# A change to a kernel

A Trainium2 kernel in raw Bass. Each change is traced through the code before it is run; then its result is given, and at the end why.

## The inputs

The reference program's inputs, by name, type and shape:

~~~text
L0_attn_x: float32 [8, 256, 128]
L0_attn_w_qkv: float32 [384, 128]
L0_attn_w_out: float32 [128, 128]
L0_ffn_router_w: float32 [128, 8]
L0_ffn_w_in: float32 [8, 128, 128]
L0_ffn_b_in: float32 [8, 128]
L0_ffn_w_out: float32 [8, 128, 128]
L0_ffn_b_out: float32 [8, 128]
~~~

## The kernel

This version passes the check below. Parts that the changes do not touch are left out, as marked.

~~~python
import concourse.bass as bass
from concourse import mybir
from contextlib import ExitStack
F32 = mybir.dt.float32
F32R = mybir.dt.float32r
BF16 = mybir.dt.bfloat16
ALU = mybir.AluOpType
ACT = mybir.ActivationFunctionType
X_AXIS = mybir.AxisListType.X
P = 128
B = 8
T = 256
E = 128
H = 16
D = E // H
NX = 8
PARTS = 3
PRODUCTS = ((0, 1), (0, 0), (0, 2), (1, 0), (1, 1), (2, 0))
ROWS = len(PRODUCTS) * D
KROWS = ROWS + PARTS
GB = 32
PAIRS = H // 2
QUADS = H // 4
TILES = B * T // P
CH = 512
CT = CH // P
NCH = B * T // CH
VW = 32
SCALE = 1.0 / float(D) ** 0.5
EPS = 1e-5
LOAD_WARM_UP = 8
WARM_UP = 30
MASKED = -(2.0 ** 100)
TWO_BF16_ONES = 1.0019378662109375
STACKS = 4
TURN_MAX, VALUES, S2, PV = 8, 12, 11, 15
COPY_O, TURN_O, TURN_ATTN, PROJECT_OUT, TURN_X1, LOGITS = 22, 23, 25, 26, 30, 31
PROJECT_QK = -14
LAST_S1, LAST_S2 = 8 * B - 1, 8 * B - 1 + S2
SCORE_JOBS = {0: (False, 0), 1: (True, 0), 2: (True, 2), 4: (False, 4), 5: (True, 4), 6: (True, 6)}
JOBS = 2 * len(SCORE_JOBS)
def batch_at(slot, offset):
    b, r = divmod(slot - offset, 8)
    return b if r == 0 and 0 <= b < B else None
def pair_at(slot):
    n = slot - S2
    return divmod(n, PAIRS) if 0 <= n < B * PAIRS else None
def quad_at(slot):
    n, r = divmod(slot - PV, 2)
    return divmod(n, QUADS) if r == 0 and 0 <= n < B * QUADS else None
def jobs_at(slot):
    b, r = divmod(slot, 8)
    if b >= B or r not in SCORE_JOBS:
        return None
    second, pair = SCORE_JOBS[r]
    return b, second, pair, b * JOBS + 2 * list(SCORE_JOBS).index(r)
def attention_moe(nc, x_t, x, wqkv_t, wout_t, router_w, w_in, b_in_t, w_out, b_out, out):
    scratch = nc.dram_tensor("scratch", [2, 2, ROWS, 2, PAIRS * T], BF16, kind="Internal").ap()
    with ExitStack() as ctx:
        def sb(name, shape, dt=F32):
            return ctx.enter_context(nc.sbuf_tensor(name, shape, dt))
        def sem(name):
            return ctx.enter_context(nc.semaphore(name))
        score_bank = [ctx.enter_context(nc.psum_tensor(f"score_bank{i}", [P, 512], F32)) for i in range(3)]
        st = ctx.enter_context(nc.psum_tensor("st", [P, 2, 512], F32))
        o_bank = ctx.enter_context(nc.psum_tensor("o_bank", [P, 512], F32))
        misc = [ctx.enter_context(nc.psum_tensor(f"misc{i}", [P, 512], F32)) for i in range(2)]
        hid_bank = [score_bank[0][:, :], score_bank[1][:, :]]
        y_bank = [score_bank[2][:, :], st[:, 0, :], st[:, 1, :], o_bank[:, :]]
        gate_bank, bias_bank = misc
        ident = sb("ident", [P, P])
        ident_bf = sb("ident_bf", [P, P], BF16)
        minus_bf = sb("minus_bf", [P, P], BF16)
        edges = sb("edges", [P, 3, 64], BF16)
        idle_rows = sb("idle_rows", [P, CH], BF16)
        half_power = sb("half_power", [P, CT])
        wqkv_sb = sb("wqkv_sb", [P, 3 * E])
        wout_sb = sb("wout_sb", [P, E])
        router_sb = sb("router_sb", [P, NX])
        b_in_sb = sb("b_in_sb", [P, NX])
        b_out_rows = sb("b_out_rows", [PARTS * GB, E])
        b_out_rest = sb("b_out_rest", [PARTS * GB, E])
        b_out_part = sb("b_out_part", [PARTS * GB, E], BF16)
        b_out_stack = sb("b_out_stack", [PARTS * GB, E], BF16)
        w_in_sb = sb("w_in_sb", [P, NX, P])
        w_in_hi = sb("w_in_hi", [P, NX, P], F32R)
# ... lines 87 to 89 left out
        x_sb = sb("x_rows", [P, TILES, E])
        parts = [sb(f"parts{i}", [P, PARTS, 2, T], BF16) for i in range(2)]
        qs = [sb(f"qs{i}", [P, PAIRS, T], BF16) for i in range(STACKS)]
        ks = [sb(f"ks{i}", [P, PAIRS, T], BF16) for i in range(STACKS)]
        v_sb = [sb(f"v{i}", [P, 2, H, VW]) for i in range(2)]
        max_parts = [sb(f"max_parts{i}", [P, 2, 2, PARTS, PAIRS]) for i in range(2)]
        max_t = sb("max_t", [2 * PARTS * PAIRS, T], BF16)
        probs = [sb(f"probs{g}", [P, 3, 4, P]) for g in range(QUADS)]
        o_t = sb("o_t", [P, 2, T])
        inv_sum = sb("inv_sum", [P, 2, H])
# ... lines 100 to 115 left out
        gate_rest = sb("gate_rest", [P, CT, NX])
        gate_parts = sb("gate_parts", [P, CT, PARTS, GB], BF16)
        gate_t = sb("gate_t", [PARTS * GB, CH], BF16)
        hid = [sb(f"hid{i}", [P, CH]) for i in range(2)]
        stats2 = sb("stats2", [P, CT, 6])
# ... lines 121 to 135 left out
        scratch_written = [sem(f"scratch_written{i}") for i in range(2)]
        stacked = [sem(f"stacked{i}") for i in range(STACKS)]
        max_stacked = [sem(f"max_stacked{i}") for i in range(STACKS)]
        v_padded = sem("v_padded")
        scores_ready, maxima = sem("scores_ready"), sem("maxima")
        max_rested, max_split = sem("max_rested"), sem("max_split")
        max_turned, max_copied = sem("max_turned"), sem("max_copied")
        st_ready, exp_done, masked, pv_done = sem("st_ready"), sem("exp_done"), sem("masked"), sem("pv_done")
        o_copied, o_turned, sums_inverted, normed = sem("o_copied"), sem("o_turned"), sem("sums_inverted"), sem("normed")
# ... lines 145 to 161 left out
        EARLY, LATE = slice(0, TILES // 2), slice(TILES // 2, TILES)
        def upper_half(ap):
            return ap.bitcast(BF16)[:, :, :, :, 1::2]
        def stacks_in(b):
            return b // STACKS + (b % STACKS > 0)
        def projection_bank(b):
            return misc[1] if b == 1 else misc[0]
        @block.sync
        def _(sp):
            def copies(b, operand, part):
                places = [c for c, product in enumerate(PRODUCTS) if product[operand] == part]
                step = places[1] - places[0]
                at = scratch.offset + ((b % 2 * 2 + operand) * len(PRODUCTS) + places[0]) * E * T
                sp.dma_start(bass.AP(scratch.tensor, at, [[T, P], [step * E * T, len(places)], [1, T]]),
                             parts[b % 2][:, part, operand, :].unsqueeze(1).to_broadcast([P, len(places), T])).then_inc(scratch_written[b % 2], 16)
            def write_parts(b):
                if b >= 2:
                    if b == 2:
                        sp.wait_ge(first_stacked[0], 64)
                        sp.wait_ge(first_stacked[1], 64)
                    else:
                        sp.wait_ge(stacked[(b - 2) % STACKS], 64 * stacks_in(b - 2))
                sp.wait_ge(part_top, b + 1)
                copies(b, 0, 0)
                copies(b, 1, 0)
                sp.wait_ge(part_mid, b + 1)
                copies(b, 0, 1)
                copies(b, 1, 1)
                sp.wait_ge(part_low, b + 1)
                q_at, k_at = PRODUCTS.index((2, 0)), len(PRODUCTS) + PRODUCTS.index((0, 2))
                at = scratch.offset + (b % 2 * 2 * len(PRODUCTS) + q_at) * E * T
                sp.dma_start(bass.AP(scratch.tensor, at, [[T, P], [(k_at - q_at) * E * T, 2], [1, T]]),
                             parts[b % 2][:, 2, :, :]).then_inc(scratch_written[b % 2], 16)
            def stack_first_q(half):
                pairs = slice(half * PAIRS // 2, (half + 1) * PAIRS // 2)
                for r in range(2):
                    sp.dma_start(qs[0][64 * r:64 * r + ROWS, pairs, :],
                                 scratch[0, 0, :, r, :].rearrange("a (n t) -> a n t", n=PAIRS)[:, pairs, :]).then_inc(first_stacked[half], 16)
            def load_columns(i):
                cols = slice(2 * i * T, (2 * i + 2) * T)
                sp.dma_start(x_t_sb[:, cols], x_t[:, cols]).then_inc(x_t_loaded[1 + i], 16)
            def load_rows(i):
                tiles = slice(4 * i, 4 * i + 4)
                sp.dma_start(x_sb[:, tiles, :], x.rearrange("(n p) e -> p n e", p=P)[:, tiles, :]).then_inc(x_loaded[i], 16)
            def stack(b):
                sp.wait_ge(scratch_written[b % 2], 80 * (b // 2 + 1))
                if b >= STACKS:
                    sp.wait_ge(st_ready, PAIRS * (b - STACKS + 1))
                for i, operand in enumerate((qs, ks)):
                    for r in range(2):
                        sp.dma_start(operand[b % STACKS][64 * r:64 * r + ROWS, :, :],
                                     scratch[b % 2, i, :, r, :].rearrange("a (n t) -> a n t", n=PAIRS)).then_inc(stacked[b % STACKS], 16)
            def stack_max(b):
                sp.wait_ge(max_copied, b + 1)
                for r in range(2):
                    sp.dma_start(qs[b % STACKS][64 * r + ROWS:64 * r + KROWS, :, :],
                                 max_t[r * PARTS * PAIRS:(r + 1) * PARTS * PAIRS, :]).then_inc(max_stacked[b % STACKS], 16)
            sp.dma_start(wqkv_sb[:, :], wqkv_t).then_inc(qkv_w_loaded, 16)
            sp.dma_start(x_t_sb[:, 0:T], x_t[:, 0:T]).then_inc(x_t_loaded[0], 16)
            sp.dma_start(x_t_sb[:, T:2 * T], x_t[:, T:2 * T]).then_inc(x_t_loaded[1], 16)
            load_columns(1)
            sp.wait_ge(b_out_zeroed, 1)
            for i in range(PARTS):
                sp.dma_start(b_out_rows[i * GB:i * GB + PARTS * NX, :],
                             bass.AP(b_out.tensor, b_out.offset, [[0, PARTS], [E, NX], [1, E]])).then_inc(b_out_loaded, 16)
            write_parts(0)
            sp.wait_ge(ones_ready, 1)
            sp.wait_ge(scratch_written[0], 80)
            for half in range(2):
                stack_first_q(half)
            write_parts(1)
            sp.wait_ge(ones_ready, 2)
            stack(1)
            sp.wait_ge(ones_ready, STACKS)
            for slot in range(LAST_S1 + 2):
                b = batch_at(slot, TURN_MAX)
                if b is not None:
                    stack_max(b)
                b = batch_at(slot, PROJECT_QK + 2)
                if b is not None:
                    write_parts(b)
                b = batch_at(slot, PROJECT_QK + 3)
                if b is not None:
                    stack(b)
                if slot == 9:
                    load_columns(2)
                    sp.dma_start(wout_sb[:, :], wout_t).then_inc(out_w_loaded, 16)
                    sp.dma_start(router_sb[:, :], router_w).then_inc(router_loaded, 16)
                    sp.dma_start(b_in_sb[:, :], b_in_t).then_inc(moe_w_loaded, 16)
                if slot == 25:
                    load_columns(3)
                if slot in (14, 30, 46, 54):
                    load_rows((14, 30, 46, 54).index(slot))
                if slot == 38:
                    sp.dma_start(w_in_sb[:, :, :], w_in.rearrange("e d h -> d e h")).then_inc(moe_w_loaded, 16)
                if slot == 51:
                    sp.dma_start(w_out_sb[:, :, :], w_out.rearrange("e h d -> h e d")).then_inc(moe_w_loaded, 16)
            for c in range(NCH):
                for half in range(2):
                    sp.wait_ge(y_normed, c * CT + 2 * half + 2)
                    at = c * CH + half * (CH // 2)
                    sp.dma_start(out[at:at + CH // 2, :].rearrange("(n p) e -> p n e", p=P),
                                 y_sb[:, 2 * half:2 * half + 2, :]).then_inc(stored[half], 16)
# ... lines 265 to 267 left out
        def _(pool):
# ... lines 269 to 299 left out
            def stack_b_out():
                pool.wait_ge(b_out_loaded, 16 * PARTS)
                pool.tensor_copy(b_out_part[:, :], b_out_rows[:, :]).then_inc(b_out_steps, 1)
                pool.wait_ge(b_out_steps, 1)
                pool.tensor_tensor(b_out_rest[:, :], b_out_rows[:, :], b_out_part[:, :], ALU.subtract).then_inc(b_out_steps, 1)
                pool.tensor_copy(b_out_stack[0:GB, :], b_out_rows[0:GB, :]).then_inc(b_out_steps, 1)
                pool.wait_ge(b_out_steps, 3)
                pool.tensor_copy(b_out_part[:, :], b_out_rest[:, :]).then_inc(b_out_steps, 1)
                pool.wait_ge(b_out_steps, 4)
                pool.tensor_copy(b_out_stack[GB:2 * GB, :], b_out_rest[GB:2 * GB, :]).then_inc(b_out_steps, 1)
                pool.wait_ge(b_out_steps, 5)
                pool.tensor_tensor(b_out_stack[2 * GB:3 * GB, :], b_out_rest[2 * GB:3 * GB, :], b_out_part[2 * GB:3 * GB, :],
                                   ALU.subtract).then_inc(b_out_steps, 1)
                pool.wait_ge(b_out_steps, 6)
            def split_gates(c):
                def block(a):
                    return gate_parts[:, :, :, a * NX:(a + 1) * NX]
                def thrice(ap):
                    return ap.unsqueeze(2).to_broadcast([P, CT, PARTS, NX])
                own = gate[:, c * CT:(c + 1) * CT, :]
                pool.wait_ge(gate_done, 1 + c // 2)
                if c:
                    pool.wait_ge(gate_turned, c)
                pool.tensor_copy(block(0), thrice(own)).then_inc(gate_split, 1)
                pool.wait_ge(gate_split, c * 4 + 1)
                pool.tensor_tensor(gate_rest[:, :, :], own, gate_parts[:, :, 0, 0:NX], ALU.subtract).then_inc(gate_split, 1)
                pool.wait_ge(gate_split, c * 4 + 2)
                pool.tensor_copy(block(1), thrice(gate_rest[:, :, :])).then_inc(gate_split, 1)
                pool.wait_ge(gate_split, c * 4 + 3)
                pool.tensor_tensor(block(2), thrice(gate_rest[:, :, :]), block(1), ALU.subtract).then_inc(gate_split, 1)
            def first_deviation(b):
                pool.wait_ge(moments_done, 2 * b + 2)
                if b:
                    pool.wait_ge(x1_done, 2 * b)
                pool.tensor_scalar(var_eps[:, :], moments[:, :, 1], EPS, None, ALU.add).then_inc(eps_added, 1)
                pool.wait_ge(eps_added, b + 1)
                pool.tensor_tensor(rstd[:, :], var_eps[:, :], half_power[:, 0:2], ALU.pow).then_inc(rstd_done, 1)
            def mask_probs(b, g):
                pool.wait_ge(exp_done, PAIRS * b + 2 * g + 2)
                own, other = probs[g][:, 0:3:2, :, :], probs[g][:, 1, :, :]
                pool.affine_select(out=own, in_=own, compare_op=ALU.is_ge, fill=0.0, base=0,
                                   pattern=[[0, 2], [0, 4], [1, P]], channel_multiplier=-1).then_inc(masked, 1)
                pool.affine_select(out=other, in_=other, compare_op=ALU.is_gt, fill=0.0, base=0,
                                   pattern=[[0, 4], [-1, P]], channel_multiplier=1).then_inc(masked, 1)
            stack_b_out()
            pool.wait_ge(half_ready, 1)
            for slot in range(LAST_S2 + 2):
                b = batch_at(slot, PROJECT_OUT + 1)
                if b is not None:
                    first_deviation(b)
                n = quad_at(slot + PV - S2 - 2)
                if n is not None:
                    mask_probs(*n)
            pool.wait_ge(gate_pad, 1)
            split_gates(0)
            first_deviation(B - 1)
            def second_deviation(c):
                for half in range(2):
                    two = slice(2 * half, 2 * half + 2)
                    pool.wait_ge(moments2_done, c * CT + 2 * half + 2)
                    pool.tensor_scalar(var2[:, two], moments2[:, two, 1], EPS, None, ALU.add).then_inc(eps2_added, 1)
                    pool.wait_ge(eps2_added, c * 2 + half + 1)
                    pool.tensor_tensor(rstd2[:, two], var2[:, two], half_power[:, two], ALU.pow).then_inc(rstd2_done, 1)
            for c in range(NCH):
                if c + 1 < NCH:
                    split_gates(c + 1)
                second_deviation(c)
        @block.scalar
        def _(act):
            def exponentials(b, p):
                g = p // 2
                if p % 2 == 0 and b:
                    act.wait_ge(pv_done, QUADS * (b - 1) + g + 1)
                act.wait_ge(st_ready, PAIRS * b + p + 1)
                two = slice(2 * (p % 2), 2 * (p % 2) + 2)
                nc.scalar.activation(probs[g][:, :, two, :].rearrange("p k j c -> p j k c"),
                                     st[:, :, 0:3 * P].rearrange("p j (k c) -> p j k c", k=3), ACT.Exp, scale=SCALE).then_inc(exp_done, 1)
            def take_top(b):
                act.wait_ge(qk_projected, b + 1)
                if b >= 2:
                    act.wait_ge(scratch_written[b % 2], 80 * (b // 2))
                nc.scalar.activation(parts[b % 2][:, 0, :, :], projection_bank(b)[:, :].rearrange("p (a t) -> p a t", a=2), ACT.Copy).then_inc(part_top, 1)
            def take_middle(b):
                act.wait_ge(part_rest, b + 1)
                nc.scalar.activation(parts[b % 2][:, 1, :, :], projection_bank(b)[:, :].rearrange("p (a t) -> p a t", a=2), ACT.Copy).then_inc(part_mid, 1)
            def copy_max(b):
                act.wait_ge(max_turned, b + 1)
                if b:
                    act.wait_ge(max_stacked[(b - 1) % STACKS], 32 * ((b - 1) // STACKS + 1))
                nc.scalar.activation(max_t[:, :], misc[0][0:2 * PARTS * PAIRS, :].bitcast(BF16)[:, 0:T], ACT.Copy).then_inc(max_copied, 1)
            def pad_v(b):
                act.wait_ge(v_projected, b + 1)
                if b >= 2:
                    act.wait_ge(pv_done, QUADS * (b - 1))
                else:
                    act.wait_ge(v_ones, 8)
                for kt in range(2):
                    for s in range(2):
                        dst = v_sb[b % 2][:, kt, :, (D + 1) * s:(D + 1) * s + D].rearrange("p (t s j) c -> p t s j c", t=2, s=2)[:, :, s, :, :]
                        src = misc[1][:, kt * E:(kt + 1) * E].rearrange("p (t s j c) -> p t s j c", t=2, s=2, j=4)[:, :, s, :, :]
                        nc.scalar.activation(dst, src, ACT.Copy).then_inc(v_padded, 1)
            def copy_output(b):
                act.wait_ge(pv_done, QUADS * (b + 1))
                if b:
                    act.wait_ge(o_turned, b)
                nc.scalar.activation(o_t[:, :, :], o_bank[:, :].rearrange("p (t q) -> p t q", t=2), ACT.Copy).then_inc(o_copied, 1)
            def copy_attention(b):
                act.wait_ge(attn_turned, b + 1)
                if b:
                    act.wait_ge(projected, b)
                nc.scalar.activation(attn_t[:, :], misc[0][:, 0:T], ACT.Copy).then_inc(attn_copied, 1)
            def copy_x1(b):
                act.wait_ge(x1_turned, b + 1)
                if b:
                    act.wait_ge(x1_lo_done, b)
                    act.wait_ge(logits_ready, b)
                nc.scalar.activation(x1_t[:, :], misc[0][:, 0:T], ACT.Copy).then_inc(x1_copied, 1)
            def copy_logits(b):
                act.wait_ge(logits_ready, b + 1)
                nc.scalar.activation(logits[:, 2 * b:2 * b + 2, :],
                                     misc[0][:, 0:2 * NX].rearrange("p (n e) -> p n e", n=2), ACT.Copy).then_inc(logits_copied, 1)
            def route_exponentials(tiles, k):
                act.wait_ge(route_shifted, k)
                nc.scalar.activation(route[1][:, tiles, :], route[0][:, tiles, :], ACT.Exp).then_inc(route_exp, 1)
            for b in range(2):
                take_top(b)
                take_middle(b)
            act.wait_ge(ones_ready, 1)
            act.wait_ge(scratch_written[0], 80)
            for half in range(2):
                for r in range(2):
                    pairs = slice(half * PAIRS // 2, (half + 1) * PAIRS // 2)
                    act.dma_start(ks[0][64 * r:64 * r + ROWS, pairs, :],
                                  scratch[0, 1, :, r, :].rearrange("a (n t) -> a n t", n=PAIRS)[:, pairs, :]).then_inc(first_stacked[half], 16)
            for slot in range(LAST_S2 + 1):
                n = pair_at(slot)
                if n is not None:
                    exponentials(*n)
                for offset, piece in ((TURN_MAX, copy_max), (TURN_ATTN, copy_attention), (PROJECT_QK, take_top), (PROJECT_QK + 1, take_middle),
                                      (VALUES, pad_v), (COPY_O, copy_output), (TURN_X1, copy_x1), (LOGITS, copy_logits)):
                    b = batch_at(slot, offset)
                    if b is not None:
                        piece(b)
                if slot == LAST_S1 + 3:
                    route_exponentials(EARLY, 1)
            def gelu(c, e):
                n = c * NX + e
                act.wait_ge(hid_ready, n + 1)
                if n >= 2:
                    act.wait_ge(y_ready, n - 1)
                nc.scalar.activation(hid[e % 2][:, :], hid_bank[e % 2], ACT.Gelu_apprx_tanh,
                                     bias=b_in_sb[:, e:e + 1]).then_inc(gelu_done, 1)
            def copy_gates(c):
                act.wait_ge(gate_turned, c + 1)
                if c:
                    act.wait_ge(bias_ready, c)
                nc.scalar.activation(gate_t[:, :], gate_bank[0:PARTS * GB, :].bitcast(BF16)[:, 0:CH], ACT.Copy).then_inc(gate_copied, 1)
            def second_norm(c, n):
                if n == 0:
                    act.wait_ge(shift2_ready, c + 1)
                if n % 2 == 0 and c:
                    act.wait_ge(stored[n // 2], c * 16)
                nc.scalar.activation(y_sb[:, n, :], x1[:, c * CT + n, :], ACT.Identity, bias=shift2[:, n:n + 1], scale=rstd2[:, n:n + 1]).then_inc(y_normed, 1)
            gelu(0, 0)
            gelu(0, 1)
            copy_output(B - 1)
            gelu(0, 2)
            copy_x1(B - 2)
            gelu(0, 3)
            copy_logits(B - 2)
            gelu(0, 4)
            copy_attention(B - 1)
            gelu(0, 5)
            gelu(0, 6)
            copy_gates(0)
            gelu(0, 7)
            for e in range(NX):
                gelu(1, e)
                if e == 1:
                    copy_x1(B - 1)
                if e == 2:
                    copy_logits(B - 1)
                if e == 4:
                    route_exponentials(LATE, 2)
                if e == 5:
# ... lines 485 to 495 left out
        def _(dve):
            links = 0
            def link(ins, meanwhile=None):
                nonlocal links
                links += 1
                ins.then_inc(routing, 1)
                if meanwhile:
                    meanwhile()
                dve.wait_ge(routing, links)
            def route_shift(tiles, last):
                wide = row_stat[0][:, tiles].unsqueeze(2).to_broadcast([P, TILES // 2, NX])
                dve.wait_ge(logits_copied, last + 1)
                link(nc.vector.tensor_reduce(row_stat[0][:, tiles], logits[:, tiles, :], X_AXIS, ALU.max))
                nc.vector.tensor_tensor(route[0][:, tiles, :], logits[:, tiles, :], wide, ALU.subtract).then_inc(route_shifted, 1)
            def choose(tiles, k, stage, meanwhile=None):
                def wide(ap):
                    return ap[:, tiles].unsqueeze(2).to_broadcast([P, TILES // 2, NX])
                def first_largest(p, one_hot):
                    r4 = route[4][:, tiles, :]
                    link(nc.vector.tensor_reduce(row_stat[3][:, tiles], p, X_AXIS, ALU.max), meanwhile)
                    link(nc.vector.tensor_tensor(r4, p, wide(row_stat[3]), ALU.is_equal), meanwhile)
                    link(nc.vector.tensor_tensor(r4, r4, rank_w[:, tiles, :], ALU.mult), meanwhile)
                    link(nc.vector.tensor_reduce(row_stat[4][:, tiles], r4, X_AXIS, ALU.max), meanwhile)
                    link(nc.vector.tensor_tensor(one_hot, r4, wide(row_stat[4]), ALU.is_equal), meanwhile)
# ... lines 520 to 535 left out
            def take_low(b):
                p = parts[b % 2]
                dve.wait_ge(part_mid, b + 1)
                nc.vector.tensor_tensor(p[:, 2, :, :], projection_bank(b)[:, :].rearrange("p (a t) -> p a t", a=2), p[:, 1, :, :],
                                        ALU.subtract).then_inc(part_low, 1)
# ... lines 541 to 553 left out
            def split_max(b):
                part = max_parts[b % 2]
                upper = upper_half(part[:, :, :, :, :])
                dve.wait_ge(maxima, JOBS * (b + 1))
                nc.vector.tensor_tensor(part[:, :, :, 1, :], part[:, :, :, 0, :], upper[:, :, :, 0, :], ALU.subtract).then_inc(max_rested, 1)
                dve.wait_ge(max_rested, b + 1)
                nc.vector.tensor_tensor(part[:, :, :, 2, :], part[:, :, :, 1, :], upper[:, :, :, 1, :], ALU.subtract).then_inc(max_split, 1)
            def normalise(b):
                turned = misc[1][:, :].rearrange("p (n t j c) -> p n t j c", n=2, t=2, j=4)
                dve.wait_ge(o_turned, b + 1)
                if b:
                    dve.wait_ge(attn_turned, b)
                for n in range(2):
                    nc.vector.reciprocal(inv_sum[:, n, :].rearrange("p (t s j) -> p t j s", t=2, s=2),
                                         turned[:, n, :, :, D:2 * (D + 1):D + 1]).then_inc(sums_inverted, 1)
                dve.wait_ge(sums_inverted, 2 * b + 2)
                for n in range(2):
                    for t in range(2):
                        src = turned[:, n, t, :, 0:2 * (D + 1)].rearrange("p j (s c) -> p s j c", s=2)[:, :, :, 0:D]
                        inv = inv_sum[:, n, t * H // 2:(t + 1) * H // 2].rearrange("p (s j) -> p s j", s=2).unsqueeze(3).to_broadcast([P, 2, 4, D])
                        dst = attn[:, n, t * 64:(t + 1) * 64].rearrange("p (s j c) -> p s j c", s=2, j=4)
                        nc.vector.tensor_tensor(dst, src, inv, ALU.mult).then_inc(normed, 1)
            def first_residual(b):
                dve.wait_ge(projected, b + 1)
                dve.wait_ge(x_loaded[b // 2], 16)
                if b:
                    dve.wait_ge(x1_done, 2 * b)
                nc.vector.tensor_tensor(resid[:, :, :], misc[1][:, 0:T].rearrange("p (n e) -> p n e", n=2),
                                        x_sb[:, 2 * b:2 * b + 2, :], ALU.add).then_inc(resid_done, 1)
            def first_stats(b):
                dve.wait_ge(resid_done, b + 1)
                for n in range(2):
                    nc.vector.bn_stats(stats[:, n, :], resid[:, n, :]).then_inc(stats_done, 1)
            def first_moments(b):
                dve.wait_ge(stats_done, 2 * b + 2)
                for n in range(2):
                    nc.vector.bn_aggr(moments[:, n, :], stats[:, n, :]).then_inc(moments_done, 1)
            def first_norm(b):
                dve.wait_ge(rstd_done, b + 1)
                for n in range(2):
                    nc.vector.tensor_scalar(x1[:, 2 * b + n, :], resid[:, n, :], moments[:, n, 0:1], rstd[:, n:n + 1],
                                            ALU.subtract, ALU.mult).then_inc(x1_done, 1)
            def split_x1(b):
                cols = slice(b * T, (b + 1) * T)
                dve.wait_ge(x1_copied, b + 1)
                nc.vector.tensor_copy(x1_hi[:, cols], x1_t[:, :]).then_inc(x1_hi_done, 1)
                dve.wait_ge(x1_hi_done, b + 1)
                nc.vector.tensor_tensor(x1_lo[:, cols], x1_t[:, :], x1_hi[:, cols].bitcast(F32), ALU.subtract).then_inc(x1_lo_done, 1)
            def split_weights():
                dve.wait_ge(moe_w_loaded, 16 * 3)
                nc.vector.tensor_copy(w_in_hi[:, :, :], w_in_sb[:, :, :]).then_inc(w_hi_done, 1)
                dve.wait_ge(w_hi_done, 1)
                nc.vector.tensor_tensor(w_in_lo[:, :, :], w_in_sb[:, :, :], w_in_hi[:, :, :].bitcast(F32), ALU.subtract).then_inc(w_lo_done, 1)
            def ones_below(i):
                nc.vector.memset(ks[i][:, :, :].rearrange("p n t -> p (n t)").bitcast(F32), TWO_BF16_ONES).then_inc(ones_ready, 1)
            nc.vector.memset(idle_rows[:, :], 0.0).then_inc(idle_zeroed, 1)
            ones_below(0)
            ones_below(1)
            take_low(0)
            take_low(1)
            ones_below(2)
            ones_below(3)
            for slot in range(LAST_S2 + 1):
                b = batch_at(slot, TURN_O + 1)
                if b is not None:
                    normalise(b)
                b = batch_at(slot, PROJECT_OUT + 1)
                if b is not None:
                    first_stats(b)
                    first_moments(b)
                b = batch_at(slot, TURN_X1 - 1)
                if b is not None:
                    first_norm(b)
                n = jobs_at(slot)
                if n is not None:
                    take_maxima(*n)
                b = batch_at(slot, TURN_MAX - 1)
                if b is not None:
                    split_max(b)
                b = batch_at(slot, PROJECT_OUT)
                if b is not None:
                    first_residual(b)
                b = batch_at(slot, PROJECT_QK + 1)
                if b is not None:
                    take_low(b)
                b = batch_at(slot, TURN_X1 + 1)
                if b is not None:
                    split_x1(b)
                if slot == LAST_S1 + 2:
                    split_weights()
                if slot == LAST_S1 + 1:
                    route_shift(EARLY, B // 2 - 1)
                if slot > LAST_S1 + 3 and slot <= LAST_S1 + 7:
                    choose(EARLY, 1, slot - LAST_S1 - 4)
            def token_rows(c, n):
                return x1[:, c * CT + n, :]
            def add_share(c, e, n):
                nc.vector.scalar_tensor_tensor(token_rows(c, n), y_bank[e % 4][:, n * E:(n + 1) * E], gate[:, c * CT + n, e:e + 1],
                                               token_rows(c, n), ALU.mult, ALU.add).then_inc(y_added, 1)
            def add_tile(c, e, n):
                if n == 0:
                    dve.wait_ge(y_ready, c * NX + e + 1)
                if e == NX - 2:
                    if n == 0:
                        dve.wait_ge(bias_added, c + 1)
                elif e:
                    dve.wait_ge(y_added, c * (NX * CT) + (e - 1) * CT + n + 1)
                add_share(c, e, n)
            def add_expert(c, e):
                for n in range(CT):
                    add_tile(c, e, n)
            def add_last_expert(c):
                dve.wait_ge(y_ready, c * NX + NX)
                for n in range(3):
                    dve.wait_ge(y_added, c * (NX * CT) + (NX - 2) * CT + n + 1)
                    add_share(c, NX - 1, n)
                second_stats(c, 0)
                dve.wait_ge(y_added, c * (NX * CT) + (NX - 1) * CT)
                add_share(c, NX - 1, 3)
                second_moments(c, 0)
                second_stats(c, 1)
                second_moments(c, 1)
            def add_bias(c):
                dve.wait_ge(bias_ready, c + 1)
                dve.wait_ge(y_added, c * (NX * CT) + (NX - 2) * CT)
                rows = x1[:, c * CT:(c + 1) * CT, :]
                nc.vector.tensor_tensor(rows, bias_bank[:, :].rearrange("p (n e) -> p n e", n=CT), rows, ALU.add).then_inc(bias_added, 1)
            def second_stats(c, half):
                dve.wait_ge(y_added, c * (NX * CT) + (NX - 1) * CT + 2 * half + 2)
                for n in (2 * half, 2 * half + 1):
                    nc.vector.bn_stats(stats2[:, n, :], token_rows(c, n)).then_inc(stats2_done, 1)
            def second_moments(c, half):
                dve.wait_ge(stats2_done, c * CT + 2 * half + 2)
                for n in (2 * half, 2 * half + 1):
                    nc.vector.bn_aggr(moments2[:, n, :], stats2[:, n, :]).then_inc(moments2_done, 1)
            def second_norm(c, half):
                dve.wait_ge(rstd2_done, c * 2 + half + 1)
                dve.wait_ge(stored[half], c * 16)
                for n in (2 * half, 2 * half + 1):
                    nc.vector.tensor_scalar(y_sb[:, n, :], token_rows(c, n), moments2[:, n, 0:1], rstd2[:, n:n + 1],
                                            ALU.subtract, ALU.mult).then_inc(y_normed, 1)
            def second_shift(c):
                dve.wait_ge(rstd2_done, c * 2 + 2)
                nc.vector.scalar_tensor_tensor(shift2[:, :], moments2[:, :, 0], -1.0, rstd2[:, :], ALU.mult, ALU.mult).then_inc(shift2_ready, 1)
# ... lines 698 to 743 left out
        def _(pe):
            mm = nc.tensor.matmul
            def keep_warm(count):
                for _ in range(count):
                    mm(o_bank[:, :], idle_rows[:, 0:P], idle_rows[:, :], start=True, stop=True)
            def project_qk(b):
                bank = projection_bank(b)
                for a in range(2):
                    last = mm(bank[:, a * T:(a + 1) * T], wqkv_sb[:, a * E:(a + 1) * E], x_t_sb[:, b * T:(b + 1) * T],
                              start=a == 0, stop=a == 1, skip_group_check=True)
                last.then_inc(qk_projected, 1)
            def subtract_top(b):
                pe.wait_ge(part_top, b + 1)
                mm(projection_bank(b)[:, :], minus_bf[:, :], parts[b % 2][:, 0, :, :], start=False, stop=True, skip_group_check=True).then_inc(part_rest, 1)
            def project_v(b):
                if b == 1:
                    pe.wait_ge(v_padded, 4)
                elif b:
                    pe.wait_ge(resid_done, b - 1)
                for kt in range(2):
                    at = b * T + kt * P
                    last = mm(misc[1][:, kt * E:(kt + 1) * E], x_t_sb[:, at:at + P], wqkv_sb[:, 2 * E:3 * E], start=True, stop=True)
                last.then_inc(v_projected, 1)
            def scores(b, second, pair, job):
                q, k = qs[b % STACKS], ks[b % STACKS]
                heads, width = (2, 192) if second else (4, P)
                if b == 0 and job % (JOBS // 2) == 0:
                    pe.wait_ge(first_stacked[job // (JOBS // 2)], 64)
                if b and job % JOBS == 0:
                    pe.wait_ge(stacked[b % STACKS], 64 * stacks_in(b))
                for r in range(2):
                    if job + r >= 3:
# ... lines 776 to 790 left out
                for i in range(heads):
                    for r in range(2):
                        rows = slice(64 * r, 64 * r + ROWS)
                        bank = score_bank[(job + r) % 3]
                        for half in range(2):
# ... lines 796 to 804 left out
            def turned_scores(b, p):
                q, k = qs[b % STACKS], ks[b % STACKS]
                if p == 0:
                    pe.wait_ge(max_stacked[b % STACKS], 32 * (b // STACKS + 1))
                if b or p:
                    pe.wait_ge(exp_done, PAIRS * b + p)
                for kt in range(2):
                    for half in range(2):
                        for r in range(2):
                            rows, cols = slice(64 * r, 64 * r + KROWS), slice(64 * half, 64 * half + 64)
                            at = kt * P + 64 * half
                            last = mm(st[cols, r, kt * T:kt * P + T], k[rows, p, at:at + 64], q[rows, p, kt * P:T], start=True, stop=True)
                last.then_inc(st_ready, 1)
            def weigh_values(b, g):
                t, s = g // 2, g % 2
                pe.wait_ge(masked, 2 * (QUADS * b + g) + 2)
                if g == 0:
                    pe.wait_ge(v_padded, 4 * b + 4)
                    if b:
                        pe.wait_ge(o_copied, b)
                for kt in range(2):
                    for j in range(4):
                        v = v_sb[b % 2][:, kt, 4 * g + j, :]
                        rows = slice(VW * j, VW * (j + 1))
                        if kt == 0:
                            last = mm(o_bank[rows, t * T:(t + 1) * T], v, probs[g][:, 0:2, j, :], start=s == 0, stop=s == 1, skip_group_check=True)
                        else:
                            last = mm(o_bank[rows, t * T + P:(t + 1) * T], v, probs[g][:, 2, j, :], start=False, stop=s == 1, skip_group_check=True)
                last.then_inc(pv_done, 1)
            def turn_max(b):
                turned = misc[0][0:2 * PARTS * PAIRS, :].bitcast(BF16)
                if b >= 3:
                    pe.wait_ge(logits_copied, b - 2)
                elif b:
                    pe.wait_ge(part_low, b + 2)
                pe.wait_ge(max_split, b + 1)
                for n in range(2):
                    upper = upper_half(max_parts[b % 2][:, :, :, :, :])[:, n, :, :, :].rearrange("p r a n -> p (r a n)")
                    last = nc.tensor.transpose(turned[:, n * P:(n + 1) * P], upper, ident_bf[:, :])
                last.then_inc(max_turned, 1)
            def turn_output(b):
                if b + 1 < B:
                    pe.wait_ge(v_padded, 4 * b + 8)
                else:
                    pe.wait_ge(resid_done, b)
                pe.wait_ge(o_copied, b + 1)
                for n in range(2):
                    for t in range(2):
                        last = nc.tensor.transpose(misc[1][:, (2 * n + t) * P:(2 * n + t + 1) * P], o_t[:, t, n * P:(n + 1) * P], ident[:, :])
                last.then_inc(o_turned, 1)
            def turn_attention(b):
                if b + 2 < B:
                    pe.wait_ge(max_copied, b + 3)
                pe.wait_ge(normed, 4 * b + 4)
                for n in range(2):
                    last = nc.tensor.transpose(misc[0][:, n * P:(n + 1) * P], attn[:, n, :], ident[:, :])
                last.then_inc(attn_turned, 1)
            def project_out(b):
                pe.wait_ge(attn_copied, b + 1)
                for n in range(2):
                    last = mm(misc[1][:, n * E:(n + 1) * E], attn_t[:, n * P:(n + 1) * P], wout_sb[:, :], start=True, stop=True)
                last.then_inc(projected, 1)
            def turn_x1(b):
                if b + 5 < B:
                    pe.wait_ge(part_low, b + 6)
                pe.wait_ge(x1_done, 2 * b + 2)
                for n in range(2):
                    last = nc.tensor.transpose(misc[0][:, n * P:(n + 1) * P], x1[:, 2 * b + n, :], ident[:, :])
                last.then_inc(x1_turned, 1)
            def route_logits(b):
                pe.wait_ge(x1_copied, b + 1)
                for n in range(2):
                    last = mm(misc[0][:, n * NX:(n + 1) * NX], x1_t[:, n * P:(n + 1) * P], router_sb[:, :], start=True, stop=True)
                last.then_inc(logits_ready, 1)
            def first_layer(c, e):
                n = c * NX + e
                if n >= 2:
                    pe.wait_ge(gelu_done, n - 1)
                cols = slice(c * CH, (c + 1) * CH)
                for i, (w, xx) in enumerate(((w_in_lo, x1_hi), (w_in_hi, x1_lo), (w_in_hi, x1_hi))):
                    last = mm(hid_bank[e % 2], w[:, e, :], xx[:, cols], start=i == 0, stop=i == 2)
                last.then_inc(hid_ready, 1)
            def second_layer(c, e):
                n = c * NX + e
                pe.wait_ge(gelu_done, n + 1)
                if n >= 4:
                    pe.wait_ge(y_added, (n - 3) * CT)
                if n == 1:
                    pe.wait_ge(exp_done, B * PAIRS)
                if n == 3:
                    pe.wait_ge(o_copied, B)
                for i in range(CT):
                    last = mm(y_bank[e % 4][:, i * E:(i + 1) * E], hid[e % 2][:, i * P:(i + 1) * P], w_out_sb[:, e, :], start=True, stop=True)
                last.then_inc(y_ready, 1)
            def turn_gates(c):
                pe.wait_ge(gate_split, c * 4 + 4)
                turned = gate_bank[0:PARTS * GB, :].bitcast(BF16)
                for n in range(CT):
                    last = nc.tensor.transpose(turned[:, n * P:(n + 1) * P], gate_parts[:, n, :, :].rearrange("p a g -> p (a g)"), ident_bf[:, :])
                last.then_inc(gate_turned, 1)
            def biases(c):
                pe.wait_ge(gate_copied, c + 1)
                if c:
                    pe.wait_ge(bias_added, c)
                else:
                    pe.wait_ge(b_out_steps, 6)
                for n in range(CT):
                    last = mm(bias_bank[:, n * E:(n + 1) * E], gate_t[:, n * P:(n + 1) * P], b_out_stack[:, :], start=True, stop=True)
                last.then_inc(bias_ready, 1)
            def unit(c, e):
                first_layer(c, e)
                second_layer(c, e - 1)
            pe.wait_ge(idle_zeroed, 1)
            keep_warm(LOAD_WARM_UP)
            pe.wait_ge(qkv_w_loaded, 16)
            pe.wait_ge(consts_ready, 1)
            for b in range(2):
                pe.wait_ge(x_t_loaded[b], 16)
                project_qk(b)
                subtract_top(b)
            pe.wait_ge(consts_ready, 7)
            keep_warm(WARM_UP)
            for slot in range(LAST_S2 + 1):
                n = pair_at(slot)
                if n is not None:
                    turned_scores(*n)
                elif slot < S2:
                    keep_warm(2)
                n = jobs_at(slot)
                if n is not None:
                    scores(*n)
                b = batch_at(slot, TURN_MAX)
                if b is not None:
                    turn_max(b)
                b = batch_at(slot, TURN_ATTN)
                if b is not None:
                    if b == 0:
                        pe.wait_ge(out_w_loaded, 16)
                    turn_attention(b)
                b = batch_at(slot, PROJECT_OUT)
                if b is not None:
                    project_out(b)
                b = batch_at(slot, PROJECT_QK)
                if b is not None:
                    if b % 2 == 0:
                        pe.wait_ge(x_t_loaded[1 + b // 2], 16)
                    if b == 2:
                        pe.wait_ge(part_low, 2)
                    elif b < 5:
                        pe.wait_ge(max_copied, b - 2)
                    else:
                        pe.wait_ge(attn_copied, b - 4)
                    project_qk(b)
                b = batch_at(slot, VALUES)
                if b is not None:
                    project_v(b)
                b = batch_at(slot, TURN_X1)
                if b is not None:
                    turn_x1(b)
                b = batch_at(slot, TURN_O)
                if b is not None:
                    turn_output(b)
                b = batch_at(slot, LOGITS)
                if b is not None:
                    if b == 0:
                        pe.wait_ge(router_loaded, 16)
                    route_logits(b)
                n = quad_at(slot)
                if n is not None:
                    weigh_values(*n)
                b = batch_at(slot, PROJECT_QK + 1)
                if b is not None:
                    subtract_top(b)
                if slot == LAST_S2 - 1:
                    pe.wait_ge(w_lo_done, 1)
                    pe.wait_ge(maxima, B * JOBS)
                    first_layer(0, 0)
            weigh_values(B - 1, QUADS - 2)
            first_layer(0, 1)
            second_layer(0, 0)
            weigh_values(B - 1, QUADS - 1)
            unit(0, 2)
            turn_x1(B - 2)
            unit(0, 3)
            route_logits(B - 2)
            turn_output(B - 1)
            unit(0, 4)
            pe.wait_ge(logits_copied, B - 1)
            turn_attention(B - 1)
            unit(0, 5)
            project_out(B - 1)
            unit(0, 6)
            turn_gates(0)
            first_layer(0, 7)
            pe.wait_ge(resid_done, B)
            biases(0)
            second_layer(0, 6)
            first_layer(1, 0)
            second_layer(0, 7)
            pe.wait_ge(gate_copied, 1)
            turn_x1(B - 1)
            unit(1, 1)
            route_logits(B - 1)
            for e in range(2, NX):
                unit(1, e)
                if e == 4:
                    pe.wait_ge(logits_copied, B)
                    turn_gates(1)
                if e == 6:
                    biases(1)
            for c in range(2, NCH):
                first_layer(c, 0)
                second_layer(c - 1, NX - 1)
                for e in range(1, NX):
                    unit(c, e)
                    if e == 4:
                        turn_gates(c)
                    if e == 6:
                        biases(c)
            second_layer(NCH - 1, NX - 1)
_OUT = (B, T, E)
def kernel(L0_attn_x, L0_attn_w_qkv, L0_attn_w_out, L0_ffn_router_w, L0_ffn_w_in, L0_ffn_b_in, L0_ffn_w_out, L0_ffn_b_out):
    import numpy as np
    import concourse.bacc as bacc
# ... lines 1029 to 1032 left out
    place = np.arange(E)
    head = 2 * (place % PAIRS) + place // PAIRS % 2
    by_dim = head * D + place // H
    wq, wk, wv = wqkv[0:E][by_dim], wqkv[E:2 * E][by_dim], wqkv[2 * E:3 * E]
# ... lines 1037 to 1049 left out
    args = [nc.dram_tensor(name, a.shape, F32, kind="ExternalInput").ap() for name, a in arrays.items()]
    args.append(nc.dram_tensor("out", (B * T, E), F32, kind="ExternalOutput").ap())
# ... lines 1052 to 1055 left out
~~~

## The check

Each version is built for the chip and then run in the instruction-level simulator with its race detector on. The run must end, and the outputs must be finite and agree with the reference within bounds. A version can fail by a data race, a semaphore race, a deadlock, NaN or inf, wrong values, a read of memory that it has not written, or a refusal by the build. The simulator fills memory that was never written with NaN and refuses most reads of bytes that still belong to an earlier tile. The race detector takes semaphore waits and drains, with what follows from them, as order. Queue order serves between TensorE's matmuls and transposes, except in the row-tile case below; on another engine it does not order a compute instruction's write after an earlier compute instruction's read, whatever the distance. It also counts as data races, when nothing orders them, two engines on one PSUM bank and 32-partition quadrant, reads included; two matmuls from different row tiles of one tiling mode into one bank and quadrant; and two Pool instructions in which different Q7 cores both read or both write the same 16 partitions, the cores being counted from each operand's start partition. A wait on an engine's compute instruction covers its earlier compute instructions. Most reads of SBUF or PSUM bytes last written under another tensor's name are refused, padding included.

## Change 1, to the kernel above

~~~diff
--- before.py
+++ after.py
@@ -33,10 +33,10 @@
 MASKED = -(2.0 ** 100)
 TWO_BF16_ONES = 1.0019378662109375
 STACKS = 4
-TURN_MAX, VALUES, S2, PV = 8, 12, 11, 15
-COPY_O, TURN_O, TURN_ATTN, PROJECT_OUT, TURN_X1, LOGITS = 22, 23, 25, 26, 30, 31
+TURN_MAX, VALUES, S2, PV = 8, 12, 10, 14
+COPY_O, TURN_O, TURN_ATTN, PROJECT_OUT, TURN_X1, LOGITS = 21, 23, 25, 26, 30, 31
 PROJECT_QK = -14
-LAST_S1, LAST_S2 = 8 * B - 1, 8 * B - 1 + S2
+LAST_S1, LAST_SLOT = 8 * B - 1, 8 * B + 10
 SCORE_JOBS = {0: (False, 0), 1: (True, 0), 2: (True, 2), 4: (False, 4), 5: (True, 4), 6: (True, 6)}
 JOBS = 2 * len(SCORE_JOBS)
 def batch_at(slot, offset):
@@ -213,9 +213,7 @@
                                      scratch[b % 2, i, :, r, :].rearrange("a (n t) -> a n t", n=PAIRS)).then_inc(stacked[b % STACKS], 16)
             def stack_max(b):
                 sp.wait_ge(max_copied, b + 1)
-                for r in range(2):
-                    sp.dma_start(qs[b % STACKS][64 * r + ROWS:64 * r + KROWS, :, :],
-                                 max_t[r * PARTS * PAIRS:(r + 1) * PARTS * PAIRS, :]).then_inc(max_stacked[b % STACKS], 16)
+                sp.dma_start(qs[b % STACKS][ROWS:KROWS, :, :], max_t[0:PARTS * PAIRS, :]).then_inc(max_stacked[b % STACKS], 16)
             sp.dma_start(wqkv_sb[:, :], wqkv_t).then_inc(qkv_w_loaded, 16)
             sp.dma_start(x_t_sb[:, 0:T], x_t[:, 0:T]).then_inc(x_t_loaded[0], 16)
             sp.dma_start(x_t_sb[:, T:2 * T], x_t[:, T:2 * T]).then_inc(x_t_loaded[1], 16)
@@ -343,7 +341,7 @@
                                    pattern=[[0, 4], [-1, P]], channel_multiplier=1).then_inc(masked, 1)
             stack_b_out()
             pool.wait_ge(half_ready, 1)
-            for slot in range(LAST_S2 + 2):
+            for slot in range(LAST_SLOT + 2):
                 b = batch_at(slot, PROJECT_OUT + 1)
                 if b is not None:
                     first_deviation(b)
@@ -387,6 +385,9 @@
                 if b:
                     act.wait_ge(max_stacked[(b - 1) % STACKS], 32 * ((b - 1) // STACKS + 1))
                 nc.scalar.activation(max_t[:, :], misc[0][0:2 * PARTS * PAIRS, :].bitcast(BF16)[:, 0:T], ACT.Copy).then_inc(max_copied, 1)
+            def stack_odd_max(b):
+                act.wait_ge(max_copied, b + 1)
+                act.dma_start(qs[b % STACKS][64 + ROWS:64 + KROWS, :, :], max_t[PARTS * PAIRS:2 * PARTS * PAIRS, :]).then_inc(max_stacked[b % STACKS], 16)
             def pad_v(b):
                 act.wait_ge(v_projected, b + 1)
                 if b >= 2:
@@ -431,11 +432,11 @@
                     pairs = slice(half * PAIRS // 2, (half + 1) * PAIRS // 2)
                     act.dma_start(ks[0][64 * r:64 * r + ROWS, pairs, :],
                                   scratch[0, 1, :, r, :].rearrange("a (n t) -> a n t", n=PAIRS)[:, pairs, :]).then_inc(first_stacked[half], 16)
-            for slot in range(LAST_S2 + 1):
+            for slot in range(LAST_SLOT + 1):
                 n = pair_at(slot)
                 if n is not None:
                     exponentials(*n)
-                for offset, piece in ((TURN_MAX, copy_max), (TURN_ATTN, copy_attention), (PROJECT_QK, take_top), (PROJECT_QK + 1, take_middle),
+                for offset, piece in ((TURN_MAX, copy_max), (TURN_MAX, stack_odd_max), (TURN_ATTN, copy_attention), (PROJECT_QK, take_top), (PROJECT_QK + 1, take_middle),
                                       (VALUES, pad_v), (COPY_O, copy_output), (TURN_X1, copy_x1), (LOGITS, copy_logits)):
                     b = batch_at(slot, offset)
                     if b is not None:
@@ -613,7 +614,7 @@
             take_low(1)
             ones_below(2)
             ones_below(3)
-            for slot in range(LAST_S2 + 1):
+            for slot in range(LAST_SLOT + 1):
                 b = batch_at(slot, TURN_O + 1)
                 if b is not None:
                     normalise(b)
@@ -924,7 +925,7 @@
                 subtract_top(b)
             pe.wait_ge(consts_ready, 7)
             keep_warm(WARM_UP)
-            for slot in range(LAST_S2 + 1):
+            for slot in range(LAST_SLOT + 1):
                 n = pair_at(slot)
                 if n is not None:
                     turned_scores(*n)
@@ -975,11 +976,10 @@
                 b = batch_at(slot, PROJECT_QK + 1)
                 if b is not None:
                     subtract_top(b)
-                if slot == LAST_S2 - 1:
+                if slot == LAST_SLOT - 1:
                     pe.wait_ge(w_lo_done, 1)
                     pe.wait_ge(maxima, B * JOBS)
                     first_layer(0, 0)
-            weigh_values(B - 1, QUADS - 2)
             first_layer(0, 1)
             second_layer(0, 0)
             weigh_values(B - 1, QUADS - 1)
~~~

### Trace

1. Hunks in order.
- Constants: `S2` 11→10, `PV` 15→14, `COPY_O` 22→21. `LAST_S2` (74) gives way to `LAST_SLOT` = 8*8+10 = 74. They set the slots of `st`, `probs`, `o_bank` and `o_t` work.
- `stack_max` on SP keeps only the first DMA, `max_t[0:24]` to `qs[...][48:51]`, with 16 on `max_stacked[b % 4]`.
- The Pool loop bound is renamed.
- ACT gains `stack_odd_max`: a wait on `max_copied`, then a DMA `max_t[24:48]` to `qs[...][112:115]`, with 16 on `max_stacked[b % 4]`.
- The ACT loop bound is renamed, and the new piece follows `copy_max` at `TURN_MAX`.
- The DVE and PE loop bounds are renamed. The `LAST_S2 - 1` test becomes `LAST_SLOT - 1`, and `weigh_values(B - 1, QUADS - 2)` after the loop goes.

2. Is each pair and quad still issued exactly once? `pair_at` gives n = slot-10, so 0..63 fall in slots 10..73, all within 0..74. `quad_at` gives slots 14, 16, ...; n=30 is slot 74 and n=31 would be slot 76. So (7,2) is now issued by the loop and (7,3) by the surviving line after it. Formerly n=29 sat at slot 73 and n=30 at 75, which is why the removed call existed. The counts agree: `pv_done` reaches 32.

3. Pool's masks: `quad_at(slot + PV - S2 - 2)` is `quad_at(slot + 2)`, so n is masked at slot 12+2n; n=0 at 12, n=31 at 74, inside `range(76)`. The needed `exp_done` 2n+2 comes from ACT slot 11+2n, and PE consumes at 14+2n. All 32 masks are issued.

4. Can Pool block itself? `first_deviation(b)` is at slot 27+8b, after mask n=7+4b at slot 26+8b, whose exponentials are at ACT slot 25+8b. The deviation needs DVE slot 27+8b, which rests on `project_out(b)` in PE slot 26+8b. The next mask, slot 28+8b, is wanted by PE at 30+8b. At the end, mask 31 (slot 74) now precedes `first_deviation(6)` (slot 75); its exponentials are at ACT slot 73 and need no deviation. No cycle.

5. Waits of the shifted PE and ACT pieces, for b=0, b=3 and b=7.
- `turned_scores(b, 0)` at 10+8b waits `max_stacked` 32*(b//4+1); SP and ACT both issue at slot 8+8b after `copy_max(b)`. For b=0 that is slot 8 then 10; for b=3, 32 then 34; for b=7, 64 then 66. SP's range ends at 64, so `stack_max(7)` is included.
- `exponentials(b, 2g)` at 10+8b+2g waits `pv_done` 4(b-1)+g+1, produced at PE slot 6+8b+2g.
- `weigh_values(b, 0)` at 14+8b waits `v_padded` from ACT slot 12+8b, and `o_copied` b from `copy_output(b-1)` at 13+8b.
- `copy_output(b)` at 21+8b waits `pv_done` 4(b+1), produced at PE slot 20+8b, and `o_turned` b from `turn_output(b-1)` at 15+8b.
- `pad_v(b)` at 12+8b waits `pv_done` 4(b-1), produced at 4+8b.
- SP's `stack(b)` at 8b-11 waits `st_ready` 8(b-3), produced by PE slot 8b-15.
Every producer named here lies in an earlier slot.

6. Could PE slot 20+8b stall before its weigh? `project_v(b+1)` comes before it there; it waits `v_padded` 4 or `resid_done` b, from DVE slot 18+8b. `turn_output(b)` at 23+8b waits `v_padded` 4b+8 from ACT slot 20+8b and `o_copied` b+1 from slot 21+8b. Slot 30+8b: `turn_x1(b)` rests on Pool slot 27+8b and DVE slots 27 and 29+8b, all ahead of the weigh it precedes. That holds.

7. The new DMA: legal and ordered? ACT's queue is HWDGE on trn2 by the Trainium skill's DMA page, and source and destination are both bf16 SBUF. Sizes are 24*256 and 3*8*256, both 6144; dim 0 carries the partitions on each side, 24..47 inside the 48 of `max_t` and 112..114 inside 128. It is the former r=1 transfer issued elsewhere. Its source is written by ACT's own `copy_max`, and issue order would not suffice, but `act.wait_ge(max_copied, b + 1)` closes that.

8. Is the destination free? The prior reader is `turned_scores(b-4, 7)`. SP had the `st_ready` wait inside `stack(b)`; that wait is not in ACT's queue. Yet ACT itself waited `st_ready` 8(b-4)+8 in `exponentials(b-4, 7)` long before slot 8+8b, so those reads are done. `scores(b)` reads rows 64..111 and `stack(b)` writes rows 64..111, so neither touches 112..114.

9. Is `max_t` overwritten early? `copy_max(b)` waits `max_stacked[(b-1) % 4]` at 32*((b-1)//4+1), which now needs SP's 16 and ACT's 16. For b=1: 32 on semaphore 0; for b=5: 64 on semaphore 0. Both reads have ended then.

10. Can the shared semaphore be met by the wrong increments? The skill's DMA page warns of two DMAs in flight on one semaphore; an intermediate value proves nothing. Here only the sum of both is waited for. The next round on the semaphore, b+4, follows `copy_max(b+4)`, hence `turn_max(b+4)` in PE, after PE's wait in `turned_scores(b, 0)`; ACT's own wait in `copy_max(b+1)` also precedes. SP's half is behind `max_copied` b+5. No ambiguity.

11. Buffers with moved neighbours. `st`: `exp_done` guards each rewrite. `o_bank`: `keep_warm(2)` now stops at slot 9, before the first weigh at slot 14, on the same PE queue; g=0 waits `o_copied`. `o_t`: `copy_output` waits `o_turned`. `probs[g]`: the `pv_done` wait comes before each rewrite. The `misc[0]` and `misc[1]` users keep their slots, and their waits name their own semaphores.

12. The seam after the loop. At slot 73 PE does the last `turned_scores`, then `first_layer(0, 0)` into `score_bank[0]` behind `maxima` and `w_lo_done`. Slot 74 holds `project_out(6)` then weigh (7,2). Next come `first_layer(0, 1)`, `second_layer(0, 0)` (waits `gelu_done` 1, ACT's first work after slot 74), then weigh (7,3). `copy_output(7)` would be slot 77, so only the explicit call after `gelu(0, 1)` runs; it waits `pv_done` 32. `second_layer(0, 1)` waits `exp_done` 64 before `st`; `second_layer(0, 3)` waits `o_copied` 8 before `o_bank`. Each quad and copy appears once, and no wait points forward.

13. Unseen lines: `take_maxima`, part of `scores`, part of `choose` and the DVE tail are left out. The loop end 74 is unchanged, so the tail's starting point is the same; all printed uses of `LAST_S2` are renamed.

14. Weighing: no fault was found. The riskiest new access is ACT's DMA into `qs` rows 112..114 and its read of `max_t`; `act.wait_ge(max_copied, b + 1)`, the earlier `st_ready` wait and the 32-count waits close it. The forecast is that this version should pass.

Verdict before the run: it passes the check (chance of passing: 91 in 100).

### Result

The version passed the check. It also gave the right result on a Trainium2 chip.

## Why change 1 passed

A near version failed with a data race:

~~~text
PsumBankConflict: PSUM bank conflict (core 0): Activation READ(o_bank) and the earlier PE WRITE(o_bank) both use PSUM bank 5, partitions 0-31, and nothing orders them: the earlier instruction is PE instruction #1681 and engine Activation is only synchronized with PE instructions through #1672.
Prior Instruction I-3880 :  PE Matmult out=[dt.float32@o_bank_set+384:[[512, 32], [1, 128]]] in=[dt.float32@probs3_set+1024:[[1536, 128], [1, 128]], dt.float32@v1_set+896:[[1024, 128], [1, 32]]] start_tensor_calc=False stop_tensor_calc=True tile_size=(128, 32) tile_position=(0, 0) 
[cut]
~~~

From that version to this one:

~~~diff
--- before.py
+++ after.py
@@ -981,5 +981,4 @@
                     pe.wait_ge(maxima, B * JOBS)
                     first_layer(0, 0)
-            weigh_values(B - 1, QUADS - 2)
             first_layer(0, 1)
             second_layer(0, 0)
~~~

The change was most fragile at the seam after PE's slot loop. With `PV` = 14, `quad_at` gives quad 30, (7,2), at slot 74, the loop's last. Only (7,3) is left for the surviving `weigh_values(B - 1, QUADS - 1)`. Each quad runs once, so `pv_done` reaches 32 only after (7,3), and `act.wait_ge(pv_done, QUADS * (b + 1))` in `copy_output(7)` really covers the last write of `o_bank`.

The near version kept `weigh_values(B - 1, QUADS - 2)`. Quad (7,2) then ran twice and the duplicate made the 32nd increment. The message's Matmult uses `probs3` and `v1`, writes `o_bank` at +384 and has start False, stop True: that is (7,3), `kt` = 1, `j` = 0 (output partitions 0 to 31). The reader is not quoted, but `copy_output(7)` is likely. Counting matmuls back from #1681, #1672 ends `first_layer(0, 1)`, which fits `gelu(0, 1)`'s wait as ACT's latest tie to PE (likely).

The rule, two engines on one PSUM bank and quadrant need an order, is in the message and the Trainium skill's PSUM page. That a count covers no instruction after the last one it counts comes from the code. In the kernel before the change `PV` = 15 put quad 30 at slot 75, outside the loop, so the same call was needed. The near version on a chip: not run.

The trace in hindsight. The forecast was right. Steps 2 and 12 decided it: slot 74 now holds quad 30, the removed call would have repeated it, and `pv_done` ends at 32 for `copy_output(7)`. Step 8 leans on `scores`, partly left out, though its `rows = slice(64 * r, 64 * r + ROWS)` is printed; step 13 rests on the unseen DVE tail. The pass settles the doubts about the split `max_stacked` increments and the ACT-issued DMA, in the simulator and, for values, on the chip run.

To carry over. When slot offsets of a software pipeline move, recount which items the loop now issues against the explicit calls after it. An item issued twice also advances its semaphore, so a later count-based wait passes before the real last write.
